# A change to a kernel

A Trainium2 kernel in raw Bass. Each change is traced through the code before it is run; then its result is given, and at the end why.

## The inputs

From the reference program:

~~~python
kernel_name = 'mk_gnn_ffn_d1_gnn_r32_d83b63'
~~~

The reference program's inputs, by name, type and shape:

~~~text
x: float32 [3125, 256]
src: int32 [53125]
dst: int32 [53125]
L0_gnn_W1: float32 [256, 256]
L0_gnn_b1: float32 [256]
L0_gnn_W2: float32 [256, 256]
L0_gnn_b2: float32 [256]
L0_gnn_W_ih: float32 [768, 256]
L0_gnn_b_ih: float32 [768]
L0_gnn_W_hh: float32 [768, 256]
L0_gnn_b_hh: float32 [768]
L0_ffn_Wg: float32 [256, 8]
L0_ffn_bg: float32 [8]
L0_ffn_bias: float32 [8]
L0_ffn_W1: float32 [8, 256, 512]
L0_ffn_b1: float32 [8, 512]
L0_ffn_W2: float32 [8, 512, 256]
L0_ffn_b2: float32 [8, 256]
~~~

## The kernel

This version passes the check below. Parts that the changes do not touch are left out, as marked.

~~~python
from contextlib import ExitStack
import concourse.bass as bass
from concourse import mybir
F32 = mybir.dt.float32
F32R = mybir.dt.float32r
F16 = mybir.dt.float16
F8 = mybir.dt.float8e4
I32 = mybir.dt.int32
U16 = mybir.dt.uint16
U32 = mybir.dt.uint32
ALU = mybir.AluOpType
ACT = mybir.ActivationFunctionType
AX = mybir.AxisListType
P = 128
N = 3125
D = 256
E = 53125
STEPS = 6
DT = D // P
NT = (N + P - 1) // P
NPAD = NT * P
TAIL = N - (NT - 1) * P
G3 = 3 * D
GT = G3 // P
WIN_TILES = (4, 4, 4, 4, 3, 3, 3)
NW = len(WIN_TILES)
WIN_T0 = [sum(WIN_TILES[:w]) for w in range(NW)]
WIN_COL = [t * P for t in WIN_T0]
WIN_LEN = [n * P for n in WIN_TILES]
WIN_LEN[-1] = N + N % 2 - WIN_COL[-1]
SW = 16
NSL = (N + SW - 1) // SW
GROUP = 4
NSL = (NSL + GROUP - 1) // GROUP * GROUP
TURNS = NSL // GROUP
ACOLS = NSL * SW
KEY = 512
NCH = (E + P - 1) // P
BE = P // 2
NB = (E + BE - 1) // BE
CG = (NB + P - 1) // P
CB = (CG + 1) // 2 * P
SLOTS = 3
TURN_SLOTS = GROUP * SLOTS
SL_T = (NSL + P - 1) // P
EXACT8 = 16
USES = (NT + 1) // 2
USE_WIN = [max(w for w in range(NW) if WIN_T0[w] <= min(2 * u + 1, NT - 1)) for u in range(USES)]
EARLY = max(u for u in range(USES) if USE_WIN[u] < NW - 1) + 1
FILL_A = sum(USE_WIN[u] < 3 for u in range(USES))
FILL_B = sum(USE_WIN[u] < 5 for u in range(USES))
GATE_OPS = 9
NX = 8
HID = 512
HT = HID // P
TILE = 512
TT = TILE // P
MAX_TILES = (2 * N + NX * (TILE - 1)) // TILE
SLOT_ROWS = (MAX_TILES + 1) * TILE
OUT_TILES = 5
BLOCKS = NX * HT
CHUNKS = 2 * DT * NX
LEAD = 6
def gnn_ffn(nc, x, src, dst, W1, b1, W2, b2, W_ih, b_ih, W_hh, b_hh, Wg, bg, bias, F1, fb1, F2, fb2, out):
    stack = ExitStack()
    with stack:
        sems = {}
        def sem(name):
            if name not in sems:
                sems[name] = stack.enter_context(nc.semaphore(name))
            return sems[name]
        def allocator(scope):
            return lambda name, shape, dt: scope.enter_context(nc.sbuf_tensor(name, shape, dt))
        sb = allocator(stack)
        bank = [stack.enter_context(nc.psum_tensor(f"bank{i}", [P, 512], F32)) for i in range(8)]
        ident = sb("ident", [P, P], F32)
# ... lines 77 to 105 left out
        x_hi = sb("x_hi", [P, DT, NPAD], F32R)
        x_lo = sb("x_lo", [P, DT, NPAD], F32R)
# ... lines 108 to 138 left out
        bb = allocator(bs)
# ... lines 140 to 151 left out
        hot_key = [bb(f"hot_key{s}", [P, NT * SW], F16) for s in range(2 * SLOTS)]
        hot_row = [bb(f"hot_row{s}", [P, P], F16) for s in range(2 * SLOTS)]
        stage = [bb(f"stage{i}", [P, NT, 2 * SW], F8) for i in range(2)]
        trash = [bb(f"trash{i}", [P, NT * SW], F16) for i in range(GROUP)]
        over = bb("over", [P, NSL], F32)
        zero_rows = bb("zero_rows", [P, D], F32)
        bound_row = bb("bound_row", [1, 2 * 2 * P], I32)
# ... lines 159 to 175 left out
        minus_exact = bb("minus_exact", [P, 1], F32)
# ... lines 177 to 190 left out
        fb = allocator(ffn)
        final = ExitStack()
        y_pair = allocator(final)("y_pair", [P, NT, 2, D], F32)
        final.close()
        f1w = [fb(f"f1w_{p}", [P, DT, NX, HID], F32R) for p in ("hi", "lo")]
        f2w = [fb(f"f2w_{p}", [P, HT, NX, D], F32R) for p in ("hi", "lo")]
        x1 = fb("x1", [P, NT, D], F32)
        hid_bias = fb("hid_bias", [P, BLOCKS], F32)
        top = fb("top", [P, 6, NT], F32)
        slot_of = fb("slot_of", [P, 2, NT], U32)
        tiles_of = fb("tiles_of", [P, NX + 1], I32)
        norm2 = ExitStack()
        nb = allocator(norm2)
        ident_r = nb("ident_r", [P, P], F32R)
        st2 = nb("st2", [P, NT, 6], F32)
# ... lines 206 to 208 left out
        norm2.close()
        gate = ExitStack()
        tb = allocator(gate)
        wg = tb("wg", [P, DT, NX], F32)
        wg_r = [tb(f"wg_{p}", [P, DT, NX], F32R) for p in ("hi", "lo")]
        bg_b = tb("bg_b", [P, 2, NX], F32)
        hid_bias_rows = tb("hid_bias_rows", [BLOCKS, P], F32)
        all_ones = tb("all_ones", [P, P], F16)
        before = tb("before", [P, P], F16)
        valid = tb("valid", [P, 2], F32)
# ... lines 219 to 222 left out
        x1_dram = nc.dram_tensor("x1_scratch", (NPAD, D), F32, kind="Internal").ap()
        slot_in = nc.dram_tensor("slot_in", (SLOT_ROWS, D), F32, kind="Internal").ap()
        slot_out = nc.dram_tensor("slot_out", (SLOT_ROWS, D), F32, kind="Internal").ap()
        plane_dram = [nc.dram_tensor(f"plane_scratch{i}", (P, NT, ACOLS), F16, kind="Internal").ap() for i in range(2)]
        bound_dram = nc.dram_tensor("bound_scratch", (2 * P, 2), I32, kind="Internal").ap()
# ... lines 228 to 230 left out
        EXACT_STORED = 32 * NSL + 1
        def if_slow(engine):
            engine.wait_ge(sem("slow_flag"), 1)
            slow = engine.value_load(slow_flag[0:1, 0:1], min_val=0, max_val=1)
            return slow
        def half(s, w, f):
            return s * (2 * NW) + 2 * w + f
        @block.sync
        def _(sp):
# ... lines 240 to 279 left out
                def load_planes(w):
                    n, c0 = WIN_LEN[w], WIN_COL[w]
                    for i in range(2):
                        sp.dma_start(planes[:, i, :, 0:n], plane_dram[i][:, :, c0:c0 + n]).then_inc(sem("planes_in"), 16)
# ... lines 284 to 294 left out
            sp.wait_ge(sem("x1_clear"), 1)
            sp.dma_start(x1[:, 0:NT - 1, :], x[0:(NT - 1) * P, :].rearrange("(t p) d -> p t d", p=P)).then_inc(sem("x_again"), 16)
            sp.dma_start(x1[0:TAIL, NT - 1, :], x[(NT - 1) * P:N, :]).then_inc(sem("x_again"), 16)
            sp.wait_ge(sem("x1_sum"), USES)
            sp.dma_start(x1_dram.rearrange("(t p) d -> p t d", p=P), x1[:]).then_inc(sem("x1_out"), 16)
            sp.wait_ge(sem("x1_norm"), NT)
            sp.dma_start(wg[:], Wg.rearrange("(t p) e -> p t e", p=P)).then_inc(sem("gate_in"), 16)
            sp.dma_start(bg_b[:, 0, :], bg.rearrange("(a e) -> a e", a=1).broadcast_to([P, NX])).then_inc(sem("gate_in"), 16)
            sp.dma_start(bg_b[:, 1, :], bias.rearrange("(a e) -> a e", a=1).broadcast_to([P, NX])).then_inc(sem("gate_in"), 16)
            sp.dma_start(hid_bias_rows[:], fb1.rearrange("e (t p) -> (e t) p", p=P)).then_inc(sem("gate_in"), 16)
            sp.wait_ge(sem("logits"), 1)
            for e in range(NX):
                sp.dma_start(out_bias[:, e, :], fb2[e:e + 1, :].broadcast_to([P, D])).then_inc(sem("out_bias_in"), 16)
            for c in range(CHUNKS):
# ... lines 309 to 318 left out
            def load_tile(r0):
                sp.dma_start(slot_x[:], slot_in[bass.ds(r0, TILE), :].rearrange("(j p) d -> p j d", p=P)).then_inc(sem("tile_in"), 16)
            load_tile(0)
            sp.dma_start(x1[:], x1_dram.rearrange("(t p) d -> p t d", p=P)).then_inc(sem("x1_in"), 16)
            tiles = sp.value_load(tiles_of[0:1, NX:NX + 1], min_val=0, max_val=MAX_TILES)
            with sp.Fori(0, tiles) as t:
# ... lines 325 to 339 left out
        INPUTS = 16 * 8
        @block.gpsimd
        def _(pool):
# ... lines 343 to 346 left out
            pool.memset(xa[:, NT - 1, :], 0.0).then_inc(sem("xa_clear"), 1)
            pool.memset(ident[:], 0.0).then_inc(sem("p0"), 1)
            pool.wait_ge(sem("p0"), 1)
            pool.affine_select(out=ident[:], in_=ident[:], compare_op=ALU.not_equal, fill=1.0, base=0,
                               pattern=[[-1, P]], channel_multiplier=1).then_inc(sem("ident_ready"), 1)
            pool.iota(block_id[:], [[1, CG * P]], base=0, channel_multiplier=0, allow_small_or_imprecise_dtypes=True).then_inc(sem("iotas"), 1)
            pool.iota(slice_id[:], [[P, 2]], base=0, channel_multiplier=1, allow_small_or_imprecise_dtypes=True).then_inc(sem("iotas"), 1)
            pool.iota(iota_key[:], [[1, NT * SW]], base=0, channel_multiplier=0, allow_small_or_imprecise_dtypes=True).then_inc(sem("iotas"), 1)
            pool.iota(iota_row[:], [[1, P]], base=0, channel_multiplier=0, allow_small_or_imprecise_dtypes=True).then_inc(sem("iotas"), 1)
            pool.iota(slice_off[:], [[KEY, NSL]], base=0, channel_multiplier=0, allow_small_or_imprecise_dtypes=True).then_inc(sem("iotas"), 1)
            pool.iota(slot_id[:], [[2, SLOTS]], base=0, channel_multiplier=0, allow_small_or_imprecise_dtypes=True).then_inc(sem("iotas"), 1)
            pool.iota(part_id[:], [[P, CG]], base=0, channel_multiplier=1, allow_small_or_imprecise_dtypes=True).then_inc(sem("iotas"), 1)
            pool.memset(minus_exact[:], -float(EXACT8)).then_inc(sem("stage_free"), 2)
            pool.memset(expo[:], -0.5).then_inc(sem("p0"), 1)
            pool.wait_ge(sem("p0"), 2)
            pool.wait_ge(sem("var_ready"), 1)
            pool.tensor_tensor(rstd[:], rstd[:], expo[:], ALU.pow).then_inc(sem("rstd_ready"), 1)
            with pool.Fori(0, TURNS) as i:
                for b in range(GROUP):
                    if b % 2:
                        pool.wait_ge(sem("stage_full"), GROUP * i + (b + 5))
                        pool.tensor_copy(adj[:].bitcast(U32)[:, :, bass.ds(i * (GROUP * SW // 4) + (b - 1) * SW // 4, 2 * SW // 4)],
                                         stage[b // 2][:].bitcast(U32)).then_inc(sem("stage_free"), 1)
            slow = if_slow(pool)
            with pool.If(slow > 0):
                with pool.Fori(0, NSL) as sl:
                    pool.wait_ge(sem("exact_hi"), sl + 2)
                    pool.tensor_tensor(exact_part[1][:], exact_sum[:], exact_part[0][:], ALU.subtract).then_inc(sem("exact_split"), 1)
            pool.wait_ge(sem("state_lo"), NW * (STEPS + 1))
            pool.memset(x1[:, NT - 1, :], 0.0).then_inc(sem("x1_clear"), 1)
            pool.memset(expo2[:], -0.5).then_inc(sem("p0"), 1)
            pool.wait_ge(sem("p0"), 3)
# ... lines 379 to 406 left out
        def chunk_dst(c):
            e, k = c // 4, c % 4
            if k < DT:
                return [w[:, k, e, :] for w in f1w]
            return [w[:, 2 * (k - DT):2 * (k - DT) + 2, e, :] for w in f2w]
        @block.vector
        def _(dve):
            chain = [0]
            def link(ins):
                chain[0] += 1
                ins.then_inc(sem("dve_prep"), 1)
                dve.wait_ge(sem("dve_prep"), chain[0])
# ... lines 419 to 544 left out
            for u in range(USES):
                m = min(2, NT - 2 * u) * P
                dve.wait_ge(sem("xt_hi"), u + 1)
                ins = v.tensor_tensor(x_lo[:, :, 2 * P * u:2 * P * u + m],
                                      bank[6 + u % 2][:, 0:DT * m].rearrange("p (t n) -> p t n", t=DT),
                                      x_hi[:, :, 2 * P * u:2 * P * u + m].bitcast(F32), ALU.subtract)
                ins.then_inc(*((sem("xt_lo"), 1) if u < USES - 1 else (sem("state_lo"), NW)))
            dve.wait_ge(sem("slot_tables"), 1)
            with dve.Fori(0, TURNS) as i:
                dve.wait_ge(sem("hots_full"), GROUP * i + GROUP)
                v.tensor_copy(turn_row[:], slot_row[:].rearrange("p a b -> p (a b)")[:, bass.ds(i * TURN_SLOTS, TURN_SLOTS)])
                v.tensor_copy(turn_key[:], slot_key[:].rearrange("p a b -> p (a b)")[:, bass.ds(i * TURN_SLOTS, TURN_SLOTS)]).then_inc(sem("turn_key"), 1)
                dve.wait_ge(sem("turn_key"), i + 1)
                for b in range(GROUP):
                    dve.wait_ge(sem("hot_free"), GROUP * i + (b + 1))
                    for s in range(SLOTS):
                        k = (b % 2) * SLOTS + s
                        v.tensor_scalar(hot_row[k][:], iota_row[:], turn_row[:, b * SLOTS + s:b * SLOTS + s + 1], None, ALU.is_equal)
                        last = v.tensor_scalar(hot_key[k][:], iota_key[:], turn_key[:, b * SLOTS + s:b * SLOTS + s + 1], None, ALU.is_equal)
                    last.then_inc(sem("hots_full"), 1)
            dve.wait_ge(sem("stage_full"), NSL + GROUP)
            link(v.tensor_reduce(more[:, SL_T:SL_T + 1], over[:], AX.X, ALU.max))
            link(v.tensor_reduce(more[:, SL_T + 1:SL_T + 2], more[:, 0:SL_T + 1], AX.X, ALU.max))
            v.tensor_scalar(more[:, SL_T + 1:SL_T + 2], more[:, SL_T + 1:SL_T + 2], 0.0, None, ALU.max).then_inc(sem("more"), 1)
# ... lines 569 to 572 left out
            dve.wait_ge(sem("slow_sum"), 1)
            v.tensor_scalar(slow_flag[:], bank[3][0:1, 0:1], 1.0, None, ALU.min).then_inc(sem("slow_flag"), 1)
            slow = if_slow(dve)
            with dve.If(slow > 0):
                v.memset(hot_key[1][:], 0.0).then_inc(sem("zero_key"), 1)
                taken = dve.alloc_register("dve_taken")
                dve.reg_mov(taken, 0)
# ... lines 580 to 597 left out
            def relu_lo(g, u):
                m = min(2, NT - 2 * u)
                dve.wait_ge(sem("relu_hi"), g + 1)
                v.scalar_tensor_tensor(r_lo[:, 2 * u:2 * u + m, :].rearrange("p t d -> p (t d)"), bank[2 + u % 2][:, 0:m * D], 0.0,
                                       r_hi[:, 2 * u:2 * u + m, :].rearrange("p t d -> p (t d)"), ALU.max, ALU.subtract)\
                 .then_inc(sem("relu_lo"), 1)
            def msg_lo(s, w):
                for f in range(DT):
                    n = WIN_LEN[w]
                    dve.wait_ge(sem("msg_hi"), half(s, w, f) + 1)
                    v.tensor_tensor(m_lo[:, f, 0:n], bank[2 * (w % 2) + f][:, 0:n], m_hi[:, f, 0:n].bitcast(F32), ALU.subtract)\
                     .then_inc(sem("msg_lo"), 1)
            def gates(s, w, f):
                n, c0 = WIN_LEN[w], WIN_COL[w]
                h = dve.snap(half(s, w, f)) if not isinstance(s, int) else half(s, w, f)
                mine = h * GATE_OPS + LEAD
                mine = dve.snap(mine) if not isinstance(s, int) else mine
                theirs = h * 3
                full = h * 4
                dg = degree[:, c0:c0 + n]
                a, z, xn = gate_a[:, 0:n], gate_z[:, 0:n], x_new[:, f, 0:n]
                def op(ins):
                    ins.then_inc(sem("gate_ops"), 1)
                dve.wait_ge(sem("gate_ops"), mine)
                dve.wait_ge(sem("gate_sums"), full + 1)
                op(v.scalar_tensor_tensor(a, dg, deg_w[:, f:f + 1], bank[4][:, 0:n], ALU.mult, ALU.add))
                dve.wait_ge(sem("gate_sums"), full + 2)
                op(v.scalar_tensor_tensor(z, dg, deg_w[:, 2 + f:3 + f], bank[5][:, 0:n], ALU.mult, ALU.add))
                dve.wait_ge(sem("gate_sums"), full + 3)
                dve.wait_ge(sem("gate_acts"), theirs + 1)
                op(v.scalar_tensor_tensor(a, bank[6][:, 0:n], hn_bias[:, f:f + 1], a, ALU.add, ALU.mult))
                dve.wait_ge(sem("gate_sums"), full + 4)
                dve.wait_ge(sem("gate_ops"), mine + 3)
                op(v.tensor_tensor(a, bank[7][:, 0:n], a, ALU.add))
                dve.wait_ge(sem("gate_ops"), mine + 4)
                op(v.scalar_tensor_tensor(a, dg, deg_w[:, 4 + f:5 + f], a, ALU.mult, ALU.add))
                dve.wait_ge(sem("gate_acts"), theirs + 3)
                op(v.tensor_tensor(xn, x_hi[:, f, c0:c0 + n].bitcast(F32), a, ALU.subtract))
                dve.wait_ge(sem("gate_ops"), mine + 6)
                op(v.tensor_tensor(xn, xn, x_lo[:, f, c0:c0 + n].bitcast(F32), ALU.add))
                dve.wait_ge(sem("gate_ops"), mine + 7)
                op(v.tensor_tensor(xn, xn, z, ALU.mult))
                dve.wait_ge(sem("gate_ops"), mine + 8)
                op(v.tensor_tensor(xn, xn, a, ALU.add))
            def state_lo(s, w):
                n, c0 = WIN_LEN[w], WIN_COL[w]
                dve.wait_ge(sem("state_hi"), NW * s + w + 1)
                v.tensor_tensor(x_lo[:, :, c0:c0 + n], x_new[:, :, 0:n], x_hi[:, :, c0:c0 + n].bitcast(F32), ALU.subtract)\
                 .then_inc(sem("state_lo"), 1)
# ... lines 647 to 665 left out
            dve.wait_ge(sem("relu_lo"), USES * STEPS + FILL_B)
            v.tensor_copy(ident_r[:], ident[:]).then_inc(sem("ident_r"), 1)
            dve.wait_ge(sem("x_again"), 32)
            for u in range(USES):
                m = min(2, NT - 2 * u)
                dve.wait_ge(sem("rows"), u + 1)
                xs = x1[:, 2 * u:2 * u + m, :].rearrange("p t d -> p (t d)")
                v.tensor_tensor(xs, xs, bank[u % 2][:, 0:m * D], ALU.add).then_inc(sem("x1_sum"), 1)
            dve.wait_ge(sem("x1_sum"), USES)
            for t in range(NT):
                last = v.bn_stats(st2[:, t, :], x1[:, t, :])
            link(last)
            for t in range(NT):
                last = v.bn_aggr(mv2[:, t, :], st2[:, t, :])
            link(last)
            v.tensor_scalar(rstd2[:], mv2[:, :, 1], 1e-5, None, ALU.add).then_inc(sem("var_ready"), 1)
            dve.wait_ge(sem("rstd_ready"), 2)
            dve.wait_ge(sem("x1_out"), 16)
            for t in range(NT):
                v.tensor_scalar(x1[:, t, :], x1[:, t, :], mv2[:, t, 0:1], rstd2[:, t:t + 1], ALU.subtract, ALU.mult)\
                 .then_inc(sem("x1_norm"), 1)
            for u in range(USES):
                m = min(2, NT - 2 * u) * P
                dve.wait_ge(sem("x2t_hi"), u + 1)
                v.tensor_tensor(x_lo[:, :, 2 * P * u:2 * P * u + m],
                                bank[2 + u % 2][:, 0:DT * m].rearrange("p (t n) -> p t n", t=DT),
                                x_hi[:, :, 2 * P * u:2 * P * u + m].bitcast(F32), ALU.subtract).then_inc(sem("x2t_lo"), 1)
            dve.wait_ge(sem("gate_in"), 64)
            dve.wait_ge(sem("x2t_lo"), USES)
            link(v.tensor_copy(wg_r[0][:], wg[:]))
            v.tensor_tensor(wg_r[1][:], wg[:], wg_r[0][:].bitcast(F32), ALU.subtract).then_inc(sem("wg_split"), 1)
            dve.wait_ge(sem("hid_bias_t"), 1)
            v.tensor_copy(hid_bias[:], bank[5][:, 0:BLOCKS]).then_inc(sem("hid_bias_sb"), 1)
            dve.wait_ge(sem("logits"), 1)
            dve.wait_ge(sem("iotas"), 10)
            lg = bank[4][:, 0:NT * NX].rearrange("p (t e) -> p t e", e=NX)
            def over_tiles(row):
                return row[:].rearrange("p (a e) -> p a e", a=1).broadcast_to([P, NT, NX])
            def over_experts(k):
                return top[:, k, :].rearrange("p (t a) -> p t a", a=1).broadcast_to([P, NT, NX])
            link(v.tensor_tensor(logit[:], lg, bg_b[:, 0:1, :].broadcast_to([P, NT, NX]), ALU.add))
            link(v.tensor_tensor(logit[:], logit[:], bg_b[:, 1:2, :].broadcast_to([P, NT, NX]), ALU.add))
            for k, hot_k in enumerate((hot1, hot2)):
# ... lines 709 to 714 left out
                if k == 0:
                    link(v.tensor_scalar(cand[:], hot_k[:], -3.0e38, None, ALU.mult))
                    link(v.tensor_tensor(logit[:], logit[:], cand[:], ALU.add))
            v.tensor_tensor(top[:, 2, :], top[:, 1, :], top[:, 0, :], ALU.subtract).then_inc(sem("top_diff"), 1)
            link(v.tensor_scalar(hot1[:, NT - 1, :], hot1[:, NT - 1, :], valid[:, 0:1], None, ALU.mult))
            link(v.tensor_scalar(hot2[:, NT - 1, :], hot2[:, NT - 1, :], valid[:, 0:1], None, ALU.mult))
# ... lines 721 to 751 left out
            def split_tile(turn):
                dve.wait_ge(sem("xt_hi2"), turn)
                for f in range(DT):
                    v.tensor_tensor(xt_lo[:, f, :], bank[4 + f][:], xt_hi[:, f, :].bitcast(F32), ALU.subtract).then_inc(sem("xt_split"), 1)
# ... lines 756 to 779 left out
            for t in range(NT):
                m = TAIL if t == NT - 1 else P
                if t % 2 == 0:
                    dve.wait_ge(sem(f"gathered{t // 2}"), 32 * min(2, NT - t))
                v.scalar_tensor_tensor(x1[0:m, t, :], y_pair[0:m, t, 0, :], top[0:m, 4, t:t + 1], x1[0:m, t, :], ALU.mult, ALU.add).then_inc(sem("first_summed"), 1)
                dve.wait_ge(sem("first_summed"), t + 1)
                v.scalar_tensor_tensor(x1[0:m, t, :], y_pair[0:m, t, 1, :], top[0:m, 5, t:t + 1], x1[0:m, t, :], ALU.mult, ALU.add).then_inc(sem("summed"), 1)
        @block.scalar
        def _(act):
            a = nc.scalar
            act.wait_ge(sem("w_tr"), 1)
            a.activation(w1t[0][:], bank[4][:].rearrange("p (t j) -> p t j", t=DT), ACT.Copy).then_inc(sem("w_hi"), 1)
            for j in range(4):
                t, c = j // 2, j % 2
                act.wait_ge(sem("w_tr"), 7 + j)
                a.activation(wht[0][:, t, c * 384:(c + 1) * 384], bank[j % 2][:, 0:384], ACT.Copy).then_inc(sem("w_hi"), 1)
            for j in range(4):
                t, c = j // 2, j % 2
                act.wait_ge(sem("wc_scaled"), 1 + j)
                a.activation(wct[0][:, t, c * 384:(c + 1) * 384], e_f[2][:].rearrange("p g e -> p (g e)")[:, 0:384], ACT.Copy).then_inc(sem("w_hi"), 1)
            for u in range(USES):
                m = min(2, NT - 2 * u) * P
                act.wait_ge(sem("xt"), u + 1)
                a.activation(x_hi[:, :, 2 * P * u:2 * P * u + m], bank[6 + u % 2][:, 0:DT * m].rearrange("p (t n) -> p t n", t=DT),
                             ACT.Copy).then_inc(sem("xt_hi"), 1)
            with act.Fori(0, TURNS) as i:
                for b in range(GROUP):
                    act.wait_ge(sem("slice_full"), GROUP * i + (b + 1))
                    if b % 2 == 0:
                        act.wait_ge(sem("stage_free"), 2 * i + (b // 2 + 1))
                    a.activation(trash[b][:], bank[b][:, 0:NT * SW], ACT.Relu, bias=minus_exact[:, 0:1],
                                 accum_out=over[:, bass.ds(GROUP * i + b, 1)])
                    a.activation(stage[b // 2][:, :, (b % 2) * SW:(b % 2 + 1) * SW], bank[b][:, 0:NT * SW].rearrange("p (q c) -> p q c", c=SW),
                                 ACT.Copy, saturate=False).then_inc(sem("stage_full"), 1)
            slow = if_slow(act)
            with act.If(slow > 0):
                with act.Fori(0, NSL) as sl:
                    act.wait_ge(sem("exact_full"), sl + 1)
                    act.wait_ge(sem("exact_stored"), 32 * sl + 1)
                    a.activation(exact_sum[:], bank[0][:, 0:NT * SW], ACT.Copy)
                    a.activation(exact_part[0][:], bank[0][:, 0:NT * SW], ACT.Copy).then_inc(sem("exact_hi"), 1)
                act.wait_ge(sem("exact_deg_sum"), NW)
                act.wait_ge(sem("exact_stored"), EXACT_STORED)
            act.wait_ge(sem("deg_done"), NW)
            def relu_hi(g, u):
                m = min(2, NT - 2 * u)
                act.wait_ge(sem("relu_sums"), g + 1)
                a.activation(r_hi[:, 2 * u:2 * u + m, :].rearrange("p t d -> p (t d)"), bank[2 + u % 2][:, 0:m * D], ACT.Relu)\
                 .then_inc(sem("relu_hi"), 1)
            def msg_hi(s, w):
                n = WIN_LEN[w]
                if w:
                    act.wait_ge(sem("gate_sums"), half(s, w, 0) * 4)
                for f in range(DT):
                    act.wait_ge(sem("msg_sums"), half(s, w, f) + 1)
                    a.activation(m_hi[:, f, 0:n], bank[2 * (w % 2) + f][:, 0:n], ACT.Copy).then_inc(sem("msg_hi"), 1)
            def gates(s, w, f):
                n = WIN_LEN[w]
                mine = half(s, w, f) * 3
                theirs = half(s, w, f) * GATE_OPS + LEAD
                act.wait_ge(sem("gate_ops"), theirs + 1)
                a.activation(gate_a[:, 0:n], gate_a[:, 0:n], ACT.Sigmoid, bias=gate_bias[:, f:f + 1]).then_inc(sem("gate_acts"), 1)
                act.wait_ge(sem("gate_ops"), theirs + 2)
                a.activation(gate_z[:, 0:n], gate_z[:, 0:n], ACT.Sigmoid, bias=gate_bias[:, 2 + f:3 + f]).then_inc(sem("gate_acts"), 1)
                act.wait_ge(sem("gate_ops"), theirs + 5)
                a.activation(gate_a[:, 0:n], gate_a[:, 0:n], ACT.Tanh, bias=gate_bias[:, 4 + f:5 + f]).then_inc(sem("gate_acts"), 1)
            def state_hi(s, w):
                n, c0 = WIN_LEN[w], WIN_COL[w]
                act.wait_ge(sem("gate_ops"), half(s, w, 2) * GATE_OPS + LEAD)
                a.activation(x_hi[:, :, c0:c0 + n], x_new[:, :, 0:n], ACT.Copy).then_inc(sem("state_hi"), 1)
            for u in range(FILL_B):
                relu_hi(u, u)
# ... lines 852 to 864 left out
                    relu_hi(USES * s + USES + u, u)
                gates(s, NW - 1, 1)
                state_hi(s, NW - 1)
            for u in range(USES):
                m = min(2, NT - 2 * u) * P
                act.wait_ge(sem("x2t"), u + 1)
                a.activation(x_hi[:, :, 2 * P * u:2 * P * u + m], bank[2 + u % 2][:, 0:DT * m].rearrange("p (t n) -> p t n", t=DT),
                             ACT.Copy).then_inc(sem("x2t_hi"), 1)
            act.wait_ge(sem("top_diff"), 1)
            a.activation(top[:, 2, :], top[:, 2, :], ACT.Exp).then_inc(sem("top_exp"), 1)
            for c in range(CHUNKS):
                act.wait_ge(sem(f"chunk_in{c % 4}"), 16 * (c // 4 + 1))
                hi, lo = chunk_dst(c)
                src_ = raw[c % 4][:] if c % 4 < DT else raw[c % 4][:].rearrange("p (t d) -> p t d", t=2)
                a.activation(hi, src_, ACT.Copy).then_inc(sem("chunk_hi"), 1)
            act.wait_ge(sem("chunk_lo"), CHUNKS)
            def tile_hi(turn):
                act.wait_ge(sem("tile_turned"), turn)
                for f in range(DT):
                    last = a.activation(xt_hi[:, f, :], bank[4 + f][:], ACT.Copy)
                last.then_inc(sem("xt_hi2"), 1)
# ... lines 886 to 902 left out
        def _(pe):
# ... lines 904 to 980 left out
                last.then_inc(sem("xt"), 1)
            pe.wait_ge(sem("w_lo"), 9)
            pe.wait_ge(sem("slot_tables"), 1)
            for name, n in (("stage_full", 4), ("hot_free", 2), ("hots_full", GROUP)):
                mm(bank[5][:, 0:2], ones_h[:], ones_h[:, 0:2], start=True, stop=True).then_inc(sem(name), n)
            with pe.Fori(0, TURNS) as i:
                for b in range(GROUP):
                    pe.wait_ge(sem("stage_full"), GROUP * i + (b + 1))
                    pe.wait_ge(sem("hots_full"), GROUP * i + (b + GROUP + 1))
                    for s in range(SLOTS):
                        k = (b % 2) * SLOTS + s
                        ins = mm(bank[b][:, 0:NT * SW], hot_row[k][:], hot_key[k][:], start=s == 0, stop=s == SLOTS - 1)
                    ins.then_inc(sem("slice_full"), 1)
                    mm(bank[5][:, 0:2], ones_h[:], ones_h[:, 0:2], start=True, stop=True).then_inc(sem("hot_free"), 1)
            pe.wait_ge(sem("stage_free"), 2 * TURNS + 2)
            pe.wait_ge(sem("state_lo"), NW)
            for w in range(NW):
                if w >= 4:
# ... lines 999 to 1003 left out
            pe.wait_ge(sem("more"), 1)
            mm(bank[3][0:1, 0:1], more[:, SL_T + 1:SL_T + 2], ones_f[:, 0:1], start=True, stop=True).then_inc(sem("slow_sum"), 1)
            pe.wait_ge(sem("deg_done"), NW)
            slow = if_slow(pe)
            with pe.If(slow > 0):
                for name in ("exact_stored", "exact_hi", "chunk_used"):
                    mm(bank[5][:, 0:2], ones_h[:], ones_h[:, 0:2], start=True, stop=True).then_inc(sem(name), 1)
                taken = pe.alloc_register("pe_taken")
                pe.reg_mov(taken, 0)
# ... lines 1013 to 1050 left out
            def messages(s, w, f, q0, q1, exact):
                n, c0 = WIN_LEN[w], WIN_COL[w]
                if exact:
                    pe.wait_ge(sem("planes_in"), (s + 1) * (32 * NW) + 32 * (w + 1))
                for q in range(q0, q1):
                    counts = [planes[:, i, q, 0:n] for i in range(2)] if exact else [adj[:, q, c0:c0 + n]]
                    todo = [(r, c) for c in counts for r in (r_hi, r_lo)]
                    for i, (r, c) in enumerate(todo):
                        last = mm(bank[2 * (w % 2) + f][:, 0:n], r[:, q, f * P:(f + 1) * P], c,
                                  start=q == 0 and i == 0, stop=q == NT - 1 and i == len(todo) - 1)
                if q1 == NT:
                    last.then_inc(sem("msg_sums"), 1)
            def gates(s, w, f):
                n, c0 = WIN_LEN[w], WIN_COL[w]
                pe.wait_ge(sem("gate_ops"), half(s, w, f) * GATE_OPS + 1)
                if f == 0:
                    pe.wait_ge(sem("msg_lo"), half(s, w, 2))
                for k, (b, parts) in enumerate(((4, (("h", f), ("m", f))), (5, (("h", 2 + f), ("m", 2 + f))),
                                                (6, (("h", 4 + f),)), (7, (("m", 4 + f),)))):
                    todo = []
                    for what, o in parts:
                        for t in range(DT):
                            if what == "h":
                                hi, lo, wt = x_hi[:, t, c0:c0 + n], x_lo[:, t, c0:c0 + n], wht
                            else:
                                hi, lo, wt = m_hi[:, t, 0:n], m_lo[:, t, 0:n], wct
                            wh, wl = (wt[i][:, t, o * P:(o + 1) * P] for i in range(2))
                            todo += [(wh, hi), (wh, lo), (wl, hi)]
                    for i, (wgt, mov) in enumerate(todo):
                        last = mm(bank[b][:, 0:n], wgt, mov, start=i == 0, stop=i == len(todo) - 1)
                    last.then_inc(sem("gate_sums"), 1)
# ... lines 1082 to 1116 left out
            for u in range(USES):
                m = min(2, NT - 2 * u)
                if u >= 2:
                    pe.wait_ge(sem("x1_sum"), u - 1)
                for k in range(m):
                    n0 = (2 * u + k) * P
                    for t in range(DT):
                        for xs in (x_hi, x_lo):
                            last = mm(bank[u % 2][:, k * D + t * P:k * D + (t + 1) * P], xs[:, t, n0:n0 + P], ident_r[:],
                                      start=k == 0 and t == 0 and xs is x_hi, stop=True, skip_group_check=True)
                last.then_inc(sem("rows"), 1)
            for u in range(USES):
                m = min(2, NT - 2 * u)
                pe.wait_ge(sem("x1_norm"), 2 * u + m)
                if u >= 2:
                    pe.wait_ge(sem("x2t_lo"), u - 1)
                for t in range(DT):
                    for k in range(m):
                        last = nc.tensor.transpose(bank[2 + u % 2][:, (t * m + k) * P:(t * m + k + 1) * P],
                                                   x1[:, 2 * u + k, t * P:(t + 1) * P], ident[:])
                last.then_inc(sem("x2t"), 1)
            pe.wait_ge(sem("x2t_lo"), USES)
            pe.wait_ge(sem("wg_split"), 1)
            nc.tensor.transpose(bank[5][:, 0:BLOCKS], hid_bias_rows[:], ident[0:BLOCKS, 0:BLOCKS]).then_inc(sem("hid_bias_t"), 1)
            for t in range(NT):
                for k in range(DT):
                    for xs in (x_hi, x_lo):
                        for ws in wg_r:
                            last = mm(bank[4][:, t * NX:(t + 1) * NX], xs[:, k, t * P:(t + 1) * P], ws[:, k, :],
                                      start=t == 0 and k == 0 and xs is x_hi and ws is wg_r[0], stop=True, skip_group_check=True)
            last.then_inc(sem("logits"), 1)
            pe.wait_ge(sem("chosen"), 1)
            sel = chosen[:].rearrange("p t e -> p (t e)")
            mm(bank[6][:, 0:NT * NX], before[:], sel, start=True, stop=True, skip_group_check=True)
            mm(bank[6][:, NT * NX:2 * NT * NX], all_ones[:], sel, start=False, stop=True, skip_group_check=True).then_inc(sem("earlier"), 1)
            def turn_tile(turn):
                pe.wait_ge(sem("tile_in"), 16 * turn)
                for f in range(DT):
                    for j in range(TT):
                        last = nc.tensor.transpose(bank[4 + f][:, j * P:(j + 1) * P], slot_x[:, j, f * P:(f + 1) * P], ident[:])
                last.then_inc(sem("tile_turned"), 1)
            pe.wait_ge(sem("hid_bias_sb"), 1)
            pe.wait_ge(sem("slot_of"), 1)
            for name, n in (("h_lo", HT), ("y_sums", 2), ("y_ready", 2), ("y_stored", 1)):
                mm(bank[5][:, 0:2], all_ones[:], before[:, 0:2], start=True, stop=True).then_inc(sem(name), n)
            turn_tile(1)
            done = pe.alloc_register("pe_tiles")
# ... lines 1164 to 1191 left out
_INS = ["x", "src", "dst"] + ["L0_gnn_" + n for n in ("W1", "b1", "W2", "b2", "W_ih", "b_ih", "W_hh", "b_hh")] \
    + ["L0_ffn_" + n for n in ("Wg", "bg", "bias", "W1", "b1", "W2", "b2")]
def kernel(**inputs):
# ... lines 1195 to 1199 left out
    for name in _INS:
        a = _np.ascontiguousarray(inputs[name])
        arrays[f"in_{name}"] = a
        args.append(nc.dram_tensor(f"in_{name}", a.shape, mybir.dt.from_np(a.dtype), kind="ExternalInput").ap())
    args.append(nc.dram_tensor("out_0", (N, D), F32, kind="ExternalOutput").ap())
# ... lines 1205 to 1208 left out
~~~

## The check

Each version is built for the chip and then run in the instruction-level simulator with its race detector on. The run must end, and the outputs must be finite and agree with the reference within bounds. A version can fail by a data race, a semaphore race, a deadlock, NaN or inf, wrong values, a read of memory that it has not written, or a refusal by the build. The simulator fills memory that was never written with NaN and refuses most reads of bytes that still belong to an earlier tile.

## Change 1, to the kernel above

~~~diff
--- before.py
+++ after.py
@@ -30,7 +30,8 @@
 WIN_LEN[-1] = N + N % 2 - WIN_COL[-1]
 SW = 16
 NSL = (N + SW - 1) // SW
-GROUP = 4
+GROUP = 28
+RING = 4
 NSL = (NSL + GROUP - 1) // GROUP * GROUP
 TURNS = NSL // GROUP
 ACOLS = NSL * SW
@@ -58,6 +59,7 @@
 MAX_TILES = (2 * N + NX * (TILE - 1)) // TILE
 SLOT_ROWS = (MAX_TILES + 1) * TILE
 OUT_TILES = 5
+LG = (NT + 3) // 4
 BLOCKS = NX * HT
 CHUNKS = 2 * DT * NX
 LEAD = 6
@@ -152,7 +154,7 @@
         hot_key = [bb(f"hot_key{s}", [P, NT * SW], F16) for s in range(2 * SLOTS)]
         hot_row = [bb(f"hot_row{s}", [P, P], F16) for s in range(2 * SLOTS)]
         stage = [bb(f"stage{i}", [P, NT, 2 * SW], F8) for i in range(2)]
-        trash = [bb(f"trash{i}", [P, NT * SW], F16) for i in range(GROUP)]
+        trash = [bb(f"trash{i}", [P, NT * SW], F16) for i in range(RING)]
         over = bb("over", [P, NSL], F32)
         zero_rows = bb("zero_rows", [P, D], F32)
         bound_row = bb("bound_row", [1, 2 * 2 * P], I32)
@@ -192,6 +194,9 @@
         final = ExitStack()
         y_pair = allocator(final)("y_pair", [P, NT, 2, D], F32)
         final.close()
+        logit_scope = ExitStack()
+        logit_t = allocator(logit_scope)("logit_t", [NX, NPAD], F32)
+        logit_scope.close()
         f1w = [fb(f"f1w_{p}", [P, DT, NX, HID], F32R) for p in ("hi", "lo")]
         f2w = [fb(f"f2w_{p}", [P, HT, NX, D], F32R) for p in ("hi", "lo")]
         x1 = fb("x1", [P, NT, D], F32)
@@ -199,6 +204,10 @@
         top = fb("top", [P, 6, NT], F32)
         slot_of = fb("slot_of", [P, 2, NT], U32)
         tiles_of = fb("tiles_of", [P, NX + 1], I32)
+        wg = fb("wg", [P, DT, NX], F32)
+        bg_b = fb("bg_b", [P, 2, NX], F32)
+        hid_bias_rows = fb("hid_bias_rows", [BLOCKS, P], F32)
+        wg_r = [fb(f"wg_{p}", [P, DT, NX], F32R) for p in ("hi", "lo")]
         norm2 = ExitStack()
         nb = allocator(norm2)
         ident_r = nb("ident_r", [P, P], F32R)
@@ -209,10 +218,6 @@
         norm2.close()
         gate = ExitStack()
         tb = allocator(gate)
-        wg = tb("wg", [P, DT, NX], F32)
-        wg_r = [tb(f"wg_{p}", [P, DT, NX], F32R) for p in ("hi", "lo")]
-        bg_b = tb("bg_b", [P, 2, NX], F32)
-        hid_bias_rows = tb("hid_bias_rows", [BLOCKS, P], F32)
         all_ones = tb("all_ones", [P, P], F16)
         before = tb("before", [P, P], F16)
         valid = tb("valid", [P, 2], F32)
@@ -295,13 +300,12 @@
             sp.wait_ge(sem("x1_clear"), 1)
             sp.dma_start(x1[:, 0:NT - 1, :], x[0:(NT - 1) * P, :].rearrange("(t p) d -> p t d", p=P)).then_inc(sem("x_again"), 16)
             sp.dma_start(x1[0:TAIL, NT - 1, :], x[(NT - 1) * P:N, :]).then_inc(sem("x_again"), 16)
-            sp.wait_ge(sem("x1_sum"), USES)
-            sp.dma_start(x1_dram.rearrange("(t p) d -> p t d", p=P), x1[:]).then_inc(sem("x1_out"), 16)
-            sp.wait_ge(sem("x1_norm"), NT)
             sp.dma_start(wg[:], Wg.rearrange("(t p) e -> p t e", p=P)).then_inc(sem("gate_in"), 16)
             sp.dma_start(bg_b[:, 0, :], bg.rearrange("(a e) -> a e", a=1).broadcast_to([P, NX])).then_inc(sem("gate_in"), 16)
             sp.dma_start(bg_b[:, 1, :], bias.rearrange("(a e) -> a e", a=1).broadcast_to([P, NX])).then_inc(sem("gate_in"), 16)
             sp.dma_start(hid_bias_rows[:], fb1.rearrange("e (t p) -> (e t) p", p=P)).then_inc(sem("gate_in"), 16)
+            sp.wait_ge(sem("x1_sum"), USES)
+            sp.dma_start(x1_dram.rearrange("(t p) d -> p t d", p=P), x1[:]).then_inc(sem("x1_out"), 16)
             sp.wait_ge(sem("logits"), 1)
             for e in range(NX):
                 sp.dma_start(out_bias[:, e, :], fb2[e:e + 1, :].broadcast_to([P, D])).then_inc(sem("out_bias_in"), 16)
@@ -364,9 +368,9 @@
             with pool.Fori(0, TURNS) as i:
                 for b in range(GROUP):
                     if b % 2:
-                        pool.wait_ge(sem("stage_full"), GROUP * i + (b + 5))
+                        pool.wait_ge(sem("stage_full"), GROUP * i + (b + 1 + RING))
                         pool.tensor_copy(adj[:].bitcast(U32)[:, :, bass.ds(i * (GROUP * SW // 4) + (b - 1) * SW // 4, 2 * SW // 4)],
-                                         stage[b // 2][:].bitcast(U32)).then_inc(sem("stage_free"), 1)
+                                         stage[b // 2 % 2][:].bitcast(U32)).then_inc(sem("stage_free"), 1)
             slow = if_slow(pool)
             with pool.If(slow > 0):
                 with pool.Fori(0, NSL) as sl:
@@ -562,7 +566,7 @@
                         v.tensor_scalar(hot_row[k][:], iota_row[:], turn_row[:, b * SLOTS + s:b * SLOTS + s + 1], None, ALU.is_equal)
                         last = v.tensor_scalar(hot_key[k][:], iota_key[:], turn_key[:, b * SLOTS + s:b * SLOTS + s + 1], None, ALU.is_equal)
                     last.then_inc(sem("hots_full"), 1)
-            dve.wait_ge(sem("stage_full"), NSL + GROUP)
+            dve.wait_ge(sem("stage_full"), NSL + RING)
             link(v.tensor_reduce(more[:, SL_T:SL_T + 1], over[:], AX.X, ALU.max))
             link(v.tensor_reduce(more[:, SL_T + 1:SL_T + 2], more[:, 0:SL_T + 1], AX.X, ALU.max))
             v.tensor_scalar(more[:, SL_T + 1:SL_T + 2], more[:, SL_T + 1:SL_T + 2], 0.0, None, ALU.max).then_inc(sem("more"), 1)
@@ -679,6 +683,11 @@
                 last = v.bn_aggr(mv2[:, t, :], st2[:, t, :])
             link(last)
             v.tensor_scalar(rstd2[:], mv2[:, :, 1], 1e-5, None, ALU.add).then_inc(sem("var_ready"), 1)
+            dve.wait_ge(sem("gate_in"), 64)
+            link(v.tensor_copy(wg_r[0][:], wg[:]))
+            v.tensor_tensor(wg_r[1][:], wg[:], wg_r[0][:].bitcast(F32), ALU.subtract).then_inc(sem("wg_split"), 1)
+            dve.wait_ge(sem("hid_bias_t"), 1)
+            v.tensor_copy(hid_bias[:], bank[5][:, 0:BLOCKS]).then_inc(sem("hid_bias_sb"), 1)
             dve.wait_ge(sem("rstd_ready"), 2)
             dve.wait_ge(sem("x1_out"), 16)
             for t in range(NT):
@@ -690,12 +699,6 @@
                 v.tensor_tensor(x_lo[:, :, 2 * P * u:2 * P * u + m],
                                 bank[2 + u % 2][:, 0:DT * m].rearrange("p (t n) -> p t n", t=DT),
                                 x_hi[:, :, 2 * P * u:2 * P * u + m].bitcast(F32), ALU.subtract).then_inc(sem("x2t_lo"), 1)
-            dve.wait_ge(sem("gate_in"), 64)
-            dve.wait_ge(sem("x2t_lo"), USES)
-            link(v.tensor_copy(wg_r[0][:], wg[:]))
-            v.tensor_tensor(wg_r[1][:], wg[:], wg_r[0][:].bitcast(F32), ALU.subtract).then_inc(sem("wg_split"), 1)
-            dve.wait_ge(sem("hid_bias_t"), 1)
-            v.tensor_copy(hid_bias[:], bank[5][:, 0:BLOCKS]).then_inc(sem("hid_bias_sb"), 1)
             dve.wait_ge(sem("logits"), 1)
             dve.wait_ge(sem("iotas"), 10)
             lg = bank[4][:, 0:NT * NX].rearrange("p (t e) -> p t e", e=NX)
@@ -806,10 +809,10 @@
                 for b in range(GROUP):
                     act.wait_ge(sem("slice_full"), GROUP * i + (b + 1))
                     if b % 2 == 0:
-                        act.wait_ge(sem("stage_free"), 2 * i + (b // 2 + 1))
-                    a.activation(trash[b][:], bank[b][:, 0:NT * SW], ACT.Relu, bias=minus_exact[:, 0:1],
+                        act.wait_ge(sem("stage_free"), GROUP // 2 * i + (b // 2 + 1))
+                    a.activation(trash[b % RING][:], bank[b % RING][:, 0:NT * SW], ACT.Relu, bias=minus_exact[:, 0:1],
                                  accum_out=over[:, bass.ds(GROUP * i + b, 1)])
-                    a.activation(stage[b // 2][:, :, (b % 2) * SW:(b % 2 + 1) * SW], bank[b][:, 0:NT * SW].rearrange("p (q c) -> p q c", c=SW),
+                    a.activation(stage[b // 2 % 2][:, :, (b % 2) * SW:(b % 2 + 1) * SW], bank[b % RING][:, 0:NT * SW].rearrange("p (q c) -> p q c", c=SW),
                                  ACT.Copy, saturate=False).then_inc(sem("stage_full"), 1)
             slow = if_slow(act)
             with act.If(slow > 0):
@@ -865,11 +868,18 @@
                     relu_hi(USES * s + USES + u, u)
                 gates(s, NW - 1, 1)
                 state_hi(s, NW - 1)
+            def logit_rows(g):
+                n = min(4, NT - 4 * g) * P
+                act.wait_ge(sem("logits_t"), g + 1)
+                a.activation(logit_t[:, g * 4 * P:g * 4 * P + n], bank[6 + g % 2][0:NX, 0:n], ACT.Copy).then_inc(sem("logit_rows"), 1)
             for u in range(USES):
                 m = min(2, NT - 2 * u) * P
                 act.wait_ge(sem("x2t"), u + 1)
                 a.activation(x_hi[:, :, 2 * P * u:2 * P * u + m], bank[2 + u % 2][:, 0:DT * m].rearrange("p (t n) -> p t n", t=DT),
                              ACT.Copy).then_inc(sem("x2t_hi"), 1)
+                if u % 2 and u > 1:
+                    logit_rows(u // 2 - 1)
+            logit_rows(LG - 1)
             act.wait_ge(sem("top_diff"), 1)
             a.activation(top[:, 2, :], top[:, 2, :], ACT.Exp).then_inc(sem("top_exp"), 1)
             for c in range(CHUNKS):
@@ -981,7 +991,7 @@
                 last.then_inc(sem("xt"), 1)
             pe.wait_ge(sem("w_lo"), 9)
             pe.wait_ge(sem("slot_tables"), 1)
-            for name, n in (("stage_full", 4), ("hot_free", 2), ("hots_full", GROUP)):
+            for name, n in (("stage_full", RING), ("hot_free", 2), ("hots_full", GROUP)):
                 mm(bank[5][:, 0:2], ones_h[:], ones_h[:, 0:2], start=True, stop=True).then_inc(sem(name), n)
             with pe.Fori(0, TURNS) as i:
                 for b in range(GROUP):
@@ -989,10 +999,10 @@
                     pe.wait_ge(sem("hots_full"), GROUP * i + (b + GROUP + 1))
                     for s in range(SLOTS):
                         k = (b % 2) * SLOTS + s
-                        ins = mm(bank[b][:, 0:NT * SW], hot_row[k][:], hot_key[k][:], start=s == 0, stop=s == SLOTS - 1)
+                        ins = mm(bank[b % RING][:, 0:NT * SW], hot_row[k][:], hot_key[k][:], start=s == 0, stop=s == SLOTS - 1)
                     ins.then_inc(sem("slice_full"), 1)
                     mm(bank[5][:, 0:2], ones_h[:], ones_h[:, 0:2], start=True, stop=True).then_inc(sem("hot_free"), 1)
-            pe.wait_ge(sem("stage_free"), 2 * TURNS + 2)
+            pe.wait_ge(sem("stage_free"), NSL // 2 + 2)
             pe.wait_ge(sem("state_lo"), NW)
             for w in range(NW):
                 if w >= 4:
@@ -1125,6 +1135,22 @@
                             last = mm(bank[u % 2][:, k * D + t * P:k * D + (t + 1) * P], xs[:, t, n0:n0 + P], ident_r[:],
                                       start=k == 0 and t == 0 and xs is x_hi, stop=True, skip_group_check=True)
                 last.then_inc(sem("rows"), 1)
+            pe.wait_ge(sem("gate_in"), 64)
+            pe.wait_ge(sem("x1_sum"), USES)
+            nc.tensor.transpose(bank[5][:, 0:BLOCKS], hid_bias_rows[:], ident[0:BLOCKS, 0:BLOCKS]).then_inc(sem("hid_bias_t"), 1)
+            pe.wait_ge(sem("wg_split"), 1)
+            def logits_of(g):
+                n = min(4, NT - 4 * g) * P
+                pe.wait_ge(sem("x2t_lo"), min(2 * g + 2, USES))
+                if g >= 2:
+                    pe.wait_ge(sem("logit_rows"), g - 1)
+                k = 0
+                for t in range(DT):
+                    for xs in (x_hi, x_lo):
+                        for ws in wg_r:
+                            last = mm(bank[6 + g % 2][0:NX, 0:n], ws[:, t, :], xs[:, t, g * 4 * P:g * 4 * P + n], start=k == 0, stop=k == 7)
+                            k += 1
+                last.then_inc(sem("logits_t"), 1)
             for u in range(USES):
                 m = min(2, NT - 2 * u)
                 pe.wait_ge(sem("x1_norm"), 2 * u + m)
@@ -1135,15 +1161,13 @@
                         last = nc.tensor.transpose(bank[2 + u % 2][:, (t * m + k) * P:(t * m + k + 1) * P],
                                                    x1[:, 2 * u + k, t * P:(t + 1) * P], ident[:])
                 last.then_inc(sem("x2t"), 1)
-            pe.wait_ge(sem("x2t_lo"), USES)
-            pe.wait_ge(sem("wg_split"), 1)
-            nc.tensor.transpose(bank[5][:, 0:BLOCKS], hid_bias_rows[:], ident[0:BLOCKS, 0:BLOCKS]).then_inc(sem("hid_bias_t"), 1)
-            for t in range(NT):
-                for k in range(DT):
-                    for xs in (x_hi, x_lo):
-                        for ws in wg_r:
-                            last = mm(bank[4][:, t * NX:(t + 1) * NX], xs[:, k, t * P:(t + 1) * P], ws[:, k, :],
-                                      start=t == 0 and k == 0 and xs is x_hi and ws is wg_r[0], stop=True, skip_group_check=True)
+                if u % 2 == 0 and u:
+                    logits_of(u // 2 - 1)
+            logits_of(LG - 1)
+            for g in range(LG):
+                pe.wait_ge(sem("logit_rows"), g + 1)
+                for t in range(4 * g, min(4 * g + 4, NT)):
+                    last = nc.tensor.transpose(bank[4][:, t * NX:(t + 1) * NX], logit_t[:, t * P:(t + 1) * P], ident[0:NX, 0:NX])
             last.then_inc(sem("logits"), 1)
             pe.wait_ge(sem("chosen"), 1)
             sel = chosen[:].rearrange("p t e -> p (t e)")
~~~

### Trace

**Step 1. The hunks, in order.**
- Constants: `GROUP` goes from 4 to 28; `RING = 4` and `LG = (NT + 3) // 4` are new.
- `trash` is counted by `RING`.
- `logit_t` [8, NPAD] F32 is new, in a scope closed at once, so it shares bytes with the start of `f1w`.
- `wg`, `bg_b`, `hid_bias_rows`, `wg_r` move from the `gate` scope to `ffn`.
- SP: the four `gate_in` DMAs move up; the `x1_norm` wait goes.
- Pool and DVE: `stage_full` counts use `RING`, and the stage index is taken modulo 2.
- DVE: the `wg_r` split and the `hid_bias` copy move before the normalisation; the `x2t_lo` wait goes.
- ACT: ring indices; new `logit_rows`, reading banks 6 and 7 and writing `logit_t`.
- PE: ring indices; the `hid_bias` transpose moves up; new `logits_of`; transposes of `logit_t` into bank 4.

**Step 2. Does the longer group keep the slice ring sound?**
NT = 25. NSL is ceil(3125/16) = 196, and 196 is a multiple of both 4 and 28, so NSL stays 196 and TURNS becomes 7.

PE waits `stage_full >= 28*i + b + 1`, with 4 given in advance. Slice j = 28i + b therefore needs slices up to j - 4 evacuated. It writes `bank[b % RING]`, and 28 % 4 = 0, so that is bank j % 4. For j = 0 and 3 the wait passes at once; for j = 4 it needs one evacuation; for j = 195 it needs 196 = 4 + 192. The bank is free each time.

**Step 3. The stage pairs.**
Pair p = 14i + b//2 uses stage p % 2, since 14 is even. ACT waits `stage_free >= 14*i + b//2 + 1` with 2 in advance, so pairs up to p - 2 have been copied. Pool waits `28*i + b + 1 + 4`, which means slice j is in place.

The last total is 98 + 2 = 100, and PE waits `NSL // 2 + 2` = 100. The `adj` word offset is 112i + 4(b-1); the last is 672 + 104 = 776, plus 8 gives 784 = 3136/4. In bounds.

**Step 4. The hot buffers.**
DVE waits `hots_full >= 28*i + 28` before it rewrites `turn_row`. The 28 given in advance make that mean all hots of earlier turns. PE waits 28i + b + 29, that is, hots through j. `hot_free` still has 2 in advance for two buffer sets. `turn_row` and `turn_key` are declared in left-out lines, and their sizes are not visible. Nothing printed contradicts the larger turn.

**Step 5. Space and overlap.**
The move adds 64 + 64 + 512 + 128 = 768 bytes to `ffn` and takes the same 768 from `gate`, so the top of `gate` does not rise. `logit_t` takes 12800 bytes inside the 32768 of the first `f1w`. The total cannot be formed from the printed lines.

Do the later writes of `f1w` disturb `logit_t`? SP waits `logits` before it loads chunks, ACT waits `chunk_in`, and `logits` comes from the last transpose. The Trainium skill's TensorE page says matmuls complete in program order, so all reads are over by then.

**Step 6. Early gate loads.**
They follow `x1_clear`, which follows `state_lo` at `NW*(STEPS+1)`, after every gate of the last step. On ACT the spare `relu_hi` calls precede the last `gates` and `state_hi`. The matching DVE order is partly left out. Pool's writes of `all_ones`, `before` and `valid` are left out too; their order against the norm2 buffers is not judged.

PE waits `gate_in` 64 and `x1_sum`, transposes `hid_bias_rows`, and only then waits `wg_split`. DVE does the split first and then waits `hid_bias_t`. Neither needs the other's later item, so there is no cycle.

**Step 7. The logits matmul.**
`bank[6 + g % 2][0:NX, 0:n]` with n = 512 fills one bank, within the 512-column limit that the skill's PSUM page gives. k runs 0..7 over 2*2*2 products, so start and stop fall on the right ones. For g = 6, n = 128. Group g needs uses 2g and 2g+1, and the wait is `min(2*g + 2, USES)`; correct.

**Step 8. Which groups does each engine serve?**
USES = 13, so u = 0..12, and LG = 7, so groups 0..6 must be made and copied.

PE calls `logits_of(u // 2 - 1)` for even u > 0: u = 2, 4, 6, 8, 10, 12 give g = 0, 1, 2, 3, 4, 5. Then `logits_of(LG - 1)` gives g = 6. All seven.

ACT calls `logit_rows(u // 2 - 1)` under `if u % 2 and u > 1`: u = 3, 5, 7, 9, 11 give g = 0, 1, 2, 3, 4. u = 12 is even and adds none. Then `logit_rows(LG - 1)` gives g = 6. Is g = 5 served anywhere else? No other printed line writes `logit_t` or increments `logit_rows`. Group 5 is never copied.

**Step 9. What follows from six copies.**
First trips: `logits_of(2)` waits `logit_rows >= 1`, met by group 0 after u = 3. At the end, `logits_of(6)` waits `>= 5`; groups 0..4 give exactly 5, so it runs and `logits_t` reaches 7. ACT's `logit_rows(6)` waits `logits_t >= 7`, copies columns 3072..3199, and `logit_rows` becomes 6.

PE's final loop then does g = 0..4 with waits 1..5. For g = 5 it waits `logit_rows >= 6`, met by the copy of group 6. It transposes `logit_t[:, 2560:3072]`, tiles 20..23. No instruction has written those columns of `logit_t`; they hold fill or the bytes of a buffer from the earlier phase.

For g = 6 it waits `>= 7`. Only six increments exist, so PE would stop for ever, `logits` would never rise, and SP and DVE would wait behind it.

**Step 10. Order of the two consequences.**
Both come from the same missing call and both are certain on every schedule. The unwritten read at t = 20 is earlier in PE's program than the wait for 7. A simulator that refuses such reads meets it before the hang. If the read were let through, the hang would follow.

**Step 11. Weighing.**
The slice ring, pair ring and moved gate loads close on printed lines. The skipped group 5 does not. The forecast is failure, first at the PE read of `logit_t` tiles 20..23, never written under that name, with deadlock on `logit_rows >= 7` as the next candidate.

Verdict before the run: it reads memory that it has not written, or goes out of bounds (chance of passing: 2 in 100).

### Result

The version deadlocked.

~~~text
DeadlockException: Deadlock detected!
simulate(): machine quiescent with 29 timeline(s) still parked — deadlock:
  core 0 I-10157: parked on SemWait { wait: SyncWait { sync_type: semaphore, id: 229, ant_name: Some("logit_rows"), wait_mode: sem_ge_imm, wait_value: Some(7), wait_reg: None }, receive_overhead_ns: 29 }
  core 0 I-209: parked on SemWait { wait: SyncWait { sync_type: semaphore, id: 121, ant_name: Some("logits"), wait_mode: sem_ge_imm, wait_value: Some(1), wait_reg: None }, receive_overhead_ns: 0 }
  core 0 I-2586: parked on SemWait { wait: SyncWait { sync_type: semaphore, id: 121, ant_name: Some("logits"), wait_mode: sem_ge_imm, wait_value: Some(1), wait_reg: None }, receive_overhead_ns: 11 }
  core 0 I-4241: parked on SemWait { wait: SyncWait { sync_type: semaphore, id: 210, ant_name: Some("top_diff"), wait_mode: sem_ge_imm, wait_value: Some(1), wait_reg: None }, receive_overhead_ns: 8 }
[cut]
~~~

## Trying a fix

Steps 8 and 9 found this fault. `core 0 I-10157` waits for `logit_rows` at 7, but ACT makes six copies, missing group 5. The listing is cut. A repair must supply `logit_rows(5)` before group 6, on ACT, because PE already makes all seven groups.

~~~diff
--- before.py
+++ after.py
@@ -880,5 +880,6 @@
                 if u % 2 and u > 1:
                     logit_rows(u // 2 - 1)
-            logit_rows(LG - 1)
+            for g in range(USES // 2 - 1, LG):
+                logit_rows(g)
             act.wait_ge(sem("top_diff"), 1)
             a.activation(top[:, 2, :], top[:, 2, :], ACT.Exp).then_inc(sem("top_exp"), 1)
~~~

The range runs over 5 and 6. `logits_of(5)` needs `logit_rows` at 4 and `logits_of(6)` needs 5, both met by the loop's copies, so ACT reaches 7 and every column of `logit_t` is written before PE reads it. No buffer or semaphore is added. The remaining risk is a fault behind the deadlock, such as Pool's unprinted writes of `all_ones` and `before` over the `norm2` bytes; the existing waits likely cover them. Chance of passing: 86 in 100.

The patched version passed the check.

The run confirms that the deadlock is gone and the outputs agree; the patched version was not run on a chip. The patch cures the fault, adds no order beyond the missing copy and gives up no part of the change. Calling `logit_rows(5)` inside the ACT loop at u = 12 would also do. The forecast guessed at left-out lines in saying that waits likely cover Pool's writes; the pass shows no fault there.

## Why change 1 failed

The waits count copies, not groups: a wait for 7 with six increments cannot end. The rule is counting in the code. Before the change PE wrote the logits straight into bank 4, so no copy by ACT had to be counted. A chip would hang as well; the Trainium skill's page on debugging hangs lists unsatisfiable semaphore waits as a cause.

The trace in hindsight. Steps 8 and 9 hold; the wrong step is 10, with the ranking in step 11. Step 10 held that "A simulator that refuses such reads meets it before the hang". It assumed without checking that `logit_t[:, 2560:3072]` would be refused as unwritten. `logit_scope.close()` frees those bytes at once, and the declaration of `f1w` follows, so `logit_t` lies over memory that other buffers share; step 9 itself allowed "the bytes of a buffer from the earlier phase", but the simulator refuses most reads of such bytes too, so the sharing does not explain why this read was not refused. The transposes ran without a refusal; the message does not say what the bytes held. The printed code showed the hang as certain by arithmetic, while the refusal was only assumed, so the deadlock deserved first place. The stale read was a second consequence of the same missing call; the patched version writes those columns before PE reads them.

To carry over. When one engine's per-group step is interleaved into another loop by parity, list the group indices that producer and consumer each serve, including the tail call, and compare the increments with the largest wait. Before ranking an unwritten read above a count that can never be met, check that the simulator refuses that read.
